# A change to a kernel

A Trainium2 kernel in Tile for eight cores. Each change is traced through the code before it is run; then its result is given, and at the end why.

## The inputs

From the reference program:

~~~python
kernel_name = 'mk_adj_preln_d4_adj_r2_86c03c'
~~~

The reference program's inputs, by name, type and shape, before any split over the cores:

~~~text
x: bfloat16 [4096, 64]
adj: bfloat16 [4096, 4096]
L0_gnn_t: bfloat16 [1]
L1_gnn_weight: bfloat16 [64, 64]
L2_gnn_W: bfloat16 [64, 64]
L2_gnn_b: bfloat16 [64]
L3_gnn_W_gat: bfloat16 [64, 64]
L3_gnn_a_gat: bfloat16 [128, 1]
L3_gnn_w_ih_e: bfloat16 [192, 128]
L3_gnn_w_hh_e: bfloat16 [192, 64]
L3_gnn_b_ih_e: bfloat16 [192]
L3_gnn_b_hh_e: bfloat16 [192]
L3_gnn_w_ih_n: bfloat16 [192, 64]
L3_gnn_w_hh_n: bfloat16 [192, 64]
L3_gnn_b_ih_n: bfloat16 [192]
L3_gnn_b_hh_n: bfloat16 [192]
~~~

## The kernel

This version passes the check below. Lines that stand in the diff are not repeated here, as marked.

~~~python
import concourse.bass as bass
from concourse import mybir
BF = mybir.dt.bfloat16
F32 = mybir.dt.float32
ALU = mybir.AluOpType
ACT = mybir.ActivationFunctionType
EPS = 1e-5
NEG = -9.0e15
ABSENT = 3.0e38
def input_shard_spec():
    ax = ("core_a", "core_b", "hbm")
    return {"adj": (ax, None), "x": (ax, None)}
def kernel(tc, ins, outs):
    nc = tc.nc
    V, S, G, T = nc.vector, nc.scalar, nc.gpsimd, nc.tensor
    adj, x, out = ins["adj"], ins["x"], outs[0]
    with (
        tc.sbuf_pool(name="sb", bufs=1) as sb,
        tc.psum_pool(name="ps", bufs=1) as pp,
# ... lines 20 to 75 stand in the diff
    ident = sb.tile([128, 128], BF, name="ident")
    V.memset(ident[:], 1.0)
# ... lines 78 to 215 stand in the diff
    rH = sb.tile([65, 2, 256], BF, name="rH")
# ... lines 217 to 376 stand in the diff
~~~

## The check

Each version is built for the chip and then run in the instruction-level simulator with its race detector on. The run must end, and the outputs must be finite and agree with the reference within bounds. A version can fail by a data race, a semaphore race, a deadlock, NaN or inf, wrong values, a read of memory that it has not written, or a refusal by the build. The simulator fills memory that was never written with NaN and refuses most reads of bytes that still belong to an earlier tile. Tile gives a tile its slot at its first write; tiles of one tag take their slots in the order in which the code first writes them, while other ready work may be reordered; a deadlock over slots is found when the kernel is built.

## Change 1, to the kernel above

~~~diff
--- before.py
+++ after.py
@@ -20,56 +20,57 @@
     ):
         def bank(i, shape, dt=F32, name="pk"):
             return pp.tile(shape, dt, name=name, tag=f"bank{i}")
-        h1g = sb.tile([128, 8, 512], BF, name="h1g")
+        h0g = sb.tile([128, 8, 256], BF, name="h0g")
+        h1g = sb.tile([128, 8, 256], BF, name="h1g")
         h2g = [sb.tile([128, 8, 128], BF, name=f"h2g{i}") for i in range(2)]
         h3g = [sb.tile([128, 8, 128], BF, name=f"h3g{i}") for i in range(2)]
-        og = sb.tile([128, 8, 256], BF, name="og")
+        og = [sb.tile([128, 8, 128], BF, name=f"og{i}") for i in range(2)]
         with tc.collective(
             replica_groups=[list(range(8))],
-            shared_outs=[h1g[:], h2g[0][:], h2g[1][:], h3g[0][:], h3g[1][:], og[:]],
-            sems=6,
+            shared_outs=[t[:] for t in (h0g, h1g, *h2g, *h3g, *og)],
+            sems=8,
         ) as cc:
-            _body(nc, tc, V, S, G, T, sb, bank, cc, ins, adj, x, out, h1g, h2g, h3g, og)
-def _body(nc, tc, V, S, G, T, sb, bank, cc, ins, adj, x, out, h1g, h2g, h3g, og):
+            _body(nc, tc, V, S, G, T, sb, bank, cc, ins, adj, x, out, h0g, h1g, h2g, h3g, og)
+SYNC = mybir.DependencyInfo(mybir.DependencyClass.Sync, mybir.DependencyReason.DATA)
+AX = mybir.AxisListType.X
+def _body(nc, tc, V, S, G, T, sb, bank, cc, ins, adj, x, out, h0g, h1g, h2g, h3g, og):
     pid = nc.sync.partition_id()
     x0 = sb.tile([128, 4, 64], BF, name="x0")
     nc.sync.dma_start(out=x0[:], in_=x[:, :].rearrange("(p t) f -> p t f", p=128))
-    nat = sb.tile([128, 4, 4096], BF, name="nat")
+    nat = [sb.tile([128, 8, 2, 512], BF, name=f"nat{i}") for i in range(2)]
     adj_v = adj[:, :].rearrange("(p m) c -> p m c", m=4)
-    def load_chunk(c):
-        nc.sync.dma_start(out=nat[:, :, 512 * c : 512 * (c + 1)], in_=adj_v[:, :, 512 * c : 512 * (c + 1)])
+    def load_chunk(i):
+        hf, r = divmod(i, 8)
+        return nc.sync.dma_start(out=nat[hf][:, r], in_=adj_v[:, 2 * hf : 2 * hf + 2, 512 * r : 512 * (r + 1)])
     w1 = sb.tile([128, 64], BF, name="w1")
     w2 = sb.tile([128, 64], BF, name="w2")
     b2 = sb.tile([128, 64], BF, name="b2")
     wg = sb.tile([128, 64], BF, name="wg")
     a12 = sb.tile([64, 2], BF, name="a12")
-    wie = sb.tile([96, 2, 2, 128], BF, name="wie")
+    wie = sb.tile([96, 2, 128], BF, name="wie")
     whe = sb.tile([96, 2, 64], BF, name="whe")
     win = sb.tile([96, 2, 64], BF, name="win")
     whn = sb.tile([96, 2, 64], BF, name="whn")
     bia = sb.tile([65, 4, 192], BF, name="bia")
     dg = sb.tile([128, 4], BF, name="dg")
-    for c in range(2):
+    EARLY = 6
+    for c in range(EARLY):
         load_chunk(c)
-    for half in (slice(0, 64), slice(64, 128)):
+    lo, hi = slice(0, 64), slice(64, 128)
+    for half in (lo, hi):
         nc.sync.dma_start(out=w1[half, :], in_=ins["L1_gnn_weight"][:, :])
+    late = [load_chunk(c) for c in range(EARLY, 16)]
+    for half in (lo, hi):
         nc.sync.dma_start(out=w2[half, :], in_=ins["L2_gnn_W"][:, :])
     nc.sync.dma_start(out=b2[:], in_=ins["L2_gnn_b"][:].partition_broadcast(128))
-    for c in range(2, 8):
-        load_chunk(c)
     with nc.allow_non_contiguous_dma(reason="diagonal and column vectors"):
         base = adj[:, :].flatten()[bass.ds(pid * 512, 511 * 4097 + 1)]
         diag = bass.AP(base.tensor, base.offset, [[4 * 4097, 128], [4097, 4]], runtime_checks=base.runtime_checks)
         nc.sync.dma_start(out=dg[:], in_=diag)
-        nc.sync.dma_start(out=a12[:, 0:1], in_=ins["L3_gnn_a_gat"][0:64, :])
-        nc.sync.dma_start(out=a12[:, 1:2], in_=ins["L3_gnn_a_gat"][64:128, :])
-    for half in (slice(0, 64), slice(64, 128)):
+        nc.sync.dma_start(out=a12[:], in_=ins["L3_gnn_a_gat"][:, :].rearrange("(i k) o -> k (i o)", i=2))
+    for half in (lo, hi):
         nc.sync.dma_start(out=wg[half, :], in_=ins["L3_gnn_W_gat"][:, :])
-    wv = ins["L3_gnn_w_ih_e"][:, :].rearrange("(g r) k -> r g k", r=96)
-    for i in range(2):
-        for d in range(2):
-            nc.sync.dma_start(out=wie[:, :, i, 64 * d : 64 * (d + 1)], in_=wv[:, :, 64 * i : 64 * (i + 1)])
-    for t, n in ((whe, "w_hh_e"), (win, "w_ih_n"), (whn, "w_hh_n")):
+    for t, n in ((wie, "w_ih_e"), (whe, "w_hh_e"), (win, "w_ih_n"), (whn, "w_hh_n")):
         nc.sync.dma_start(out=t[:], in_=ins["L3_gnn_" + n][:, :].rearrange("(g r) k -> r g k", r=96))
     for i, n in enumerate(("b_ih_e", "b_hh_e", "b_ih_n", "b_hh_n")):
         nc.sync.dma_start(out=bia[64:65, i, :], in_=ins["L3_gnn_" + n][:].unsqueeze(0))
@@ -78,138 +79,143 @@
     G.affine_select(out=ident[:], in_=ident[:], compare_op=ALU.is_equal, fill=0.0, base=0, pattern=[[-1, 128]], channel_multiplier=1)
     eps = sb.tile([128, 1], F32, name="eps")
     V.memset(eps[:], EPS)
+    ones = sb.tile([128, 128], BF, name="ones")
+    V.memset(ones[:], 1.0)
+    onesf = sb.tile([128, 1], F32, name="onesf")
+    V.memset(onesf[:], 1.0)
     xc = sb.tile([128, 4, 64], F32, name="xc")
     mu = sb.tile([128, 4], F32, name="mu")
-    junk = sb.tile([128, 4, 64], F32, name="junk")
-    ssq = sb.tile([128, 4], F32, name="ssq")
-    sd = sb.tile([128, 4], F32, name="sd")
-    rstd = sb.tile([128, 4], F32, name="rstd")
-    def norm_relu(src, dst, ms):
-        n = len(ms)
-        sl = slice(ms[0], ms[-1] + 1)
-        for m in ms:
-            V.scalar_tensor_tensor(out=junk[:, m, :], in0=src[:, m, :], scalar=1.0, in1=src[:, m, :], op0=ALU.mult, op1=ALU.mult, accum_out=ssq[:, m : m + 1])
-        S.activation(out=sd[:, sl], in_=ssq[:, sl], func=ACT.Sqrt, bias=eps[:], scale=1.0 / 64)
-        V.reciprocal(rstd[:, sl], sd[:, sl])
-        V.scalar_tensor_tensor(out=dst, in0=src[:, sl, :], scalar=0.0, in1=rstd[:, sl].unsqueeze(2).to_broadcast([128, n, 64]), op0=ALU.max, op1=ALU.mult)
-    def center(dst, src, mean):
-        V.tensor_reduce(out=mean, in_=src, axis=mybir.AxisListType.X, op=ALU.add)
-        V.tensor_scalar(out=mean, in0=mean, scalar1=1.0 / 64, scalar2=None, op0=ALU.mult)
-        V.tensor_tensor(out=dst, in0=src, in1=mean.unsqueeze(2).to_broadcast([128, 4, 64]), op=ALU.subtract)
+    def rows(hf):
+        return slice(2 * hf, 2 * hf + 2)
+    def norm_relu(tag, hf, dst):
+        sl = rows(hf)
+        junk = sb.tile([128, 2, 64], F32, name="junk" + tag)
+        ssq = sb.tile([128, 2], F32, name="ssq" + tag)
+        sd = sb.tile([128, 2], F32, name="sd" + tag)
+        rstd = sb.tile([128, 2], F32, name="rstd" + tag)
+        for j in range(2):
+            m = 2 * hf + j
+            V.scalar_tensor_tensor(out=junk[:, j, :], in0=xc[:, m, :], scalar=1.0, in1=xc[:, m, :], op0=ALU.mult, op1=ALU.mult, accum_out=ssq[:, j : j + 1])
+        S.activation(out=sd[:], in_=ssq[:], func=ACT.Sqrt, bias=eps[:], scale=1.0 / 64)
+        V.reciprocal(rstd[:], sd[:])
+        return V.scalar_tensor_tensor(out=dst, in0=xc[:, sl, :], scalar=0.0, in1=rstd[:].unsqueeze(2).to_broadcast([128, 2, 64]), op0=ALU.max, op1=ALU.mult)
+    def center(dst, src, total):
+        V.tensor_reduce(out=total, in_=src, axis=AX, op=ALU.add)
+        V.scalar_tensor_tensor(out=dst, in0=total.unsqueeze(2).to_broadcast([128, 2, 64]), scalar=-1.0 / 64, in1=src, op0=ALU.mult, op1=ALU.add)
+    def send(i, dst, src):
+        inc = cc.remote_dma_broadcast_einops(dst, src, remote_sem=cc.sems[i], repeat="R p f -> S p R f")
+        cc.wait_inc(cc.sems[i], inc, acquire=[dst])
     h0 = sb.tile([128, 4, 64], BF, name="h0")
+    h1 = sb.tile([128, 4, 64], BF, name="h1")
     xt = sb.tile([128, 4, 64], F32, name="xt")
-    mtmp = sb.tile([128, 4], F32, name="mtmp")
-    center(xc[:], x0[:], mtmp[:])
-    norm_relu(xc, h0[:], [0, 1, 2, 3])
-    V.scalar_tensor_tensor(out=xt[:], in0=h0[:], scalar=-0.1, in1=x0[:], op0=ALU.mult, op1=ALU.add)
-    center(xc[:], xt[:], mu[:])
-    h01 = sb.tile([128, 4, 128], BF, name="h01")
-    V.tensor_copy(h01[:, :, 0:64], h0[:])
-    norm_relu(xc, h01[:, :, 64:128], [0, 1, 2, 3])
-    inc = cc.remote_dma_broadcast_einops(h1g[:], h01[:].rearrange("p a b -> p (a b)"), remote_sem=cc.sems[0], repeat="R p f -> S p R f")
-    cc.wait_inc(cc.sems[0], inc, acquire=[h1g[:]])
-    hg01 = h1g[:].rearrange("p r (t f) -> p r t f", t=4)
-    aT = sb.tile([128, 8, 4, 512], BF, name="aT")
-    mP = sb.tile([128, 8, 4, 512], BF, name="mP")
-    mM = sb.tile([128, 8, 4, 512], BF, name="mM")
-    yT = [bank(0, [128, 256], name="yT1a"), bank(1, [128, 256], name="yT1b")]
-    def product(acc, mats, hs, halves, first, last, same=False):
-        for hf in halves:
-            n = len(hs)
-            for i, (r, t, h) in enumerate(hs):
-                for g in range(2):
-                    if len(mats) == 1 and (i % 2) != g:
-                        continue
-                    lo = i < 2 if len(mats) == 1 else i == 0
-                    hi = i >= n - 2 if len(mats) == 1 else i == n - 1
-                    T.matmul(
-                        acc[hf][64 * g : 64 * g + 64, :],
-                        lhsT=h,
-                        rhs=mats[g if len(mats) == 2 else 0][:, r, t, 256 * hf : 256 * hf + 256],
-                        start=first and lo,
-                        stop=last and hi,
-                    )
-    ev = 0
-    for r in range(8):
-        for tp in range(2):
-            pt = bank(2 + (2 * r + tp) % 4, [128, 2, 4, 128], BF, name="pt")
-            for t2 in range(2):
-                for m in range(4):
-                    T.transpose(pt[:, t2, m, :], nat[:, m, bass.ds(512 * r + 2 * tp + t2, 128, step=4)], ident[:])
-            dst = aT[:, r, 2 * tp : 2 * tp + 2, :].rearrange("p t (m q) -> p t m q", m=4)
-            if tp == 0:
-                V.tensor_copy(dst, pt[:])
-            else:
-                S.copy(dst, pt[:])
-        product(yT, [aT], [(r, t, hg01[:, r, t, 64:128]) for t in range(4)], (0, 1), r == 0, r == 7)
-    sgn = sb.tile([128, 4096], BF, name="sgn")
-    cS = sb.tile([128, 4], F32, name="cS")
-    cM = sb.tile([128, 4], F32, name="cM")
-    cnt = sb.tile([128, 4, 3], F32, name="cnt")
-    for m in range(4):
-        S.activation(out=sgn[:], in_=nat[:, m, :], func=ACT.Sign, accum_out=cS[:, m : m + 1])
-        V.tensor_scalar(out=sgn[:], in0=nat[:, m, :], scalar1=0.0, scalar2=0.0, op0=ALU.is_lt, op1=ALU.add, accum_out=cM[:, m : m + 1])
-    mN = sb.tile([128, 8, 4, 512], BF, name="mN", tag="nat")
-    for r in range(8):
-        V.tensor_scalar(out=mP[:, r], in0=aT[:, r], scalar1=0.0, scalar2=None, op0=ALU.is_gt)
-        V.tensor_scalar(out=mM[:, r], in0=aT[:, r], scalar1=0.0, scalar2=None, op0=ALU.is_lt)
-        V.tensor_scalar(out=mN[:, r], in0=aT[:, r], scalar1=0.0, scalar2=None, op0=ALU.min)
+    t0 = sb.tile([128, 4], F32, name="t0")
+    t1 = sb.tile([128, 4], F32, name="t1")
+    for hf in range(2):
+        center(xc[:, rows(hf), :], x0[:, rows(hf), :], t0[:, rows(hf)])
+    for hf in range(2):
+        norm_relu(f"0{hf}", hf, h0[:, rows(hf), :])
+    for hf in range(2):
+        sl = rows(hf)
+        V.scalar_tensor_tensor(out=xt[:, sl, :], in0=h0[:, sl, :], scalar=-0.1, in1=xc[:, sl, :], op0=ALU.mult, op1=ALU.add)
+        center(xc[:, sl, :], xt[:, sl, :], t1[:, sl])
+    for hf in range(2):
+        last = norm_relu(f"1{hf}", hf, h1[:, rows(hf), :])
+    send(0, h1g[:], h1[:].rearrange("p a b -> p (a b)"))
+    tc.add_manual_dep(late[0].ins, last.ins.name, SYNC, reason="the first all-gather goes ahead of the rest of adj")
+    for a, b in zip(late[1:], late[:-1]):
+        tc.add_manual_dep(a.ins, b.ins.name, mybir.DependencyInfo(mybir.DependencyClass.NoSync, mybir.DependencyReason.DATA), reason="load order")
+    G.tensor_tensor(out=mu[:], in0=t0[:], in1=t1[:], op=ALU.add)
+    G.tensor_scalar(out=mu[:], in0=mu[:], scalar1=1.0 / 64, scalar2=None, op0=ALU.mult)
+    def tiles(hg, rs=range(8), ts=range(4)):
+        return [(r, t, hg[:].rearrange("p r (t f) -> p r t f", f=64)[:, r, t, :]) for r in rs for t in ts]
+    def pieces(hg, pc):
+        return [(r, 2 * pc + t2, hg[pc][:, r, 64 * t2 : 64 * t2 + 64]) for r in range(8) for t2 in range(2)]
+    aT = [sb.tile([128, 8, 4, 256], BF, name=f"aT{i}") for i in range(2)]
+    mP = [sb.tile([128, 8, 4, 256], BF, name=f"mP{i}") for i in range(2)]
+    def product(acc, mat, hs, first, last):
+        n = len(hs)
+        for i, (r, t, h) in enumerate(hs):
+            g = i % 2
+            T.matmul(acc[64 * g : 64 * g + 64, :], lhsT=h, rhs=mat[:, r, t, :], start=first and i < 2, stop=last and i >= n - 2)
     def centered(w, name):
         wc = sb.tile([128, 65], BF, name=name)
         mn = sb.tile([128, 1], F32, name=name + "m")
-        V.tensor_reduce(out=mn[:], in_=w[:], axis=mybir.AxisListType.X, op=ALU.add)
-        V.tensor_scalar(out=mn[:], in0=mn[:], scalar1=1.0 / 64, scalar2=None, op0=ALU.mult)
-        V.tensor_scalar(out=wc[:, 0:64], in0=w[:], scalar1=mn[:], scalar2=None, op0=ALU.subtract)
-        V.tensor_copy(wc[:, 64:65], mn[:])
+        V.tensor_reduce(out=mn[:], in_=w[:], axis=AX, op=ALU.add)
+        G.tensor_scalar(out=mn[:], in0=mn[:], scalar1=1.0 / 64, scalar2=None, op0=ALU.mult)
+        G.tensor_scalar(out=wc[:, 0:64], in0=w[:], scalar1=mn[:], scalar2=None, op0=ALU.subtract)
+        G.tensor_copy(wc[:, 64:65], mn[:])
         return wc
     w1c = centered(w1, "w1c")
-    w2c = centered(w2, "w2c")
-    bc = sb.tile([128, 64], F32, name="bc")
-    bm = sb.tile([128, 1], F32, name="bm")
-    V.tensor_reduce(out=bm[:], in_=b2[:], axis=mybir.AxisListType.X, op=ALU.add)
-    V.tensor_scalar(out=bm[:], in0=bm[:], scalar1=1.0 / 64, scalar2=None, op0=ALU.mult)
-    V.tensor_scalar(out=bc[:], in0=b2[:], scalar1=bm[:], scalar2=None, op0=ALU.subtract)
-    yS = sb.tile([128, 512], BF, name="yS")
-    def dense_half(hf, yps, wc, hdst, zbank):
-        V.tensor_copy(yS[:, 256 * hf : 256 * hf + 256], yps[:])
-        z = bank(zbank, [128, 2, 65], name="z")
-        for j in range(2):
-            m = 2 * hf + j
-            T.matmul(z[:, j, :], lhsT=yS[:, 128 * m : 128 * m + 128], rhs=wc[:], start=True, stop=True)
-        sl = slice(2 * hf, 2 * hf + 2)
+    def dense_half(tag, hf, yps, wc, hdst):
+        ys = sb.tile([128, 256], BF, name="ys" + tag)
+        V.tensor_copy(ys[:], yps[:])
+        z = bank(6 + hf, [128, 2, 65], name="z")
+        for j in range(2):
+            T.matmul(z[:, j, :], lhsT=ys[:, 128 * j : 128 * j + 128], rhs=wc[:], start=True, stop=True)
+        sl = rows(hf)
         V.tensor_tensor(out=xc[:, sl, :], in0=xc[:, sl, :], in1=z[:, :, 0:64], op=ALU.add)
-        norm_relu(xc, hdst, [2 * hf, 2 * hf + 1])
+        norm_relu(tag, hf, hdst)
         V.tensor_tensor(out=mu[:, sl], in0=mu[:, sl], in1=z[:, :, 64], op=ALU.add)
     h2 = sb.tile([128, 4, 64], BF, name="h2")
-    for hf in range(2):
-        dense_half(hf, yT[hf], w1c, h2[:, 2 * hf : 2 * hf + 2, :], 6 + hf)
-        inc = cc.remote_dma_broadcast_einops(h2g[hf][:], h2[:, 2 * hf : 2 * hf + 2, :].rearrange("p a b -> p (a b)"), remote_sem=cc.sems[1 + hf], repeat="R p f -> S p R f")
-    for hf in range(2):
-        cc.wait_inc(cc.sems[1 + hf], inc, acquire=[h2g[hf][:]])
-    V.tensor_tensor(out=xc[:], in0=xc[:], in1=bc[:].unsqueeze(1).to_broadcast([128, 4, 64]), op=ALU.add)
-    def pieces(hg, pc):
-        return [(r, 2 * pc + t2, hg[pc][:, r, 64 * t2 : 64 * t2 + 64]) for r in range(8) for t2 in range(2)]
-    y0 = bank(2, [128, 4, 64], name="y0")
+    y1 = [bank(hf, [128, 256], name=f"y1{hf}") for hf in range(2)]
+    for hf in range(2):
+        for r in range(8):
+            pt = bank(4 + r % 2, [128, 4, 2, 128], BF, name="pt")
+            for t in range(4):
+                for j in range(2):
+                    T.transpose(pt[:, t, j, :], nat[hf][:, r, j, bass.ds(t, 128, step=4)], ident[:])
+            dst = aT[hf][:, r].rearrange("p t (m q) -> p t m q", m=2)
+            if r % 8 in (1, 3, 5):
+                S.copy(dst, pt[:])
+            else:
+                V.tensor_copy(dst, pt[:])
+        for r in range(8):
+            product(y1[hf], aT[hf], tiles(h1g, [r]), r == 0, r == 7)
+        dense_half(f"2{hf}", hf, y1[hf], w1c, h2[:, rows(hf), :])
+        send(1 + hf, h2g[hf][:], h2[:, rows(hf), :].rearrange("p a b -> p (a b)"))
+    w2c = centered(w2, "w2c")
+    bm = sb.tile([128, 1], F32, name="bm")
+    V.tensor_reduce(out=bm[:], in_=b2[:], axis=AX, op=ALU.add)
+    G.tensor_scalar(out=bm[:], in0=bm[:], scalar1=1.0 / 64, scalar2=None, op0=ALU.mult)
+    bc = sb.tile([128, 64], F32, name="bc")
+    G.tensor_scalar(out=bc[:], in0=b2[:], scalar1=bm[:], scalar2=None, op0=ALU.subtract)
+    for hf in range(2):
+        G.tensor_tensor(out=xc[:, rows(hf), :], in0=xc[:, rows(hf), :], in1=bc[:].unsqueeze(1).to_broadcast([128, 2, 64]), op=ALU.add)
+    send(7, h0g[:], h0[:].rearrange("p a b -> p (a b)"))
+    h3 = sb.tile([128, 4, 64], BF, name="h3")
+    y2 = [bank(2 + hf, [128, 256], name=f"y2{hf}") for hf in range(2)]
+    for hf in range(2):
+        product(y2[hf], aT[hf], pieces(h2g, 0), True, False)
+    for hf in range(2):
+        product(y2[hf], aT[hf], pieces(h2g, 1), False, True)
+        dense_half(f"3{hf}", hf, y2[hf], w2c, h3[:, rows(hf), :])
+        send(3 + hf, h3g[hf][:], h3[:, rows(hf), :].rearrange("p a b -> p (a b)"))
+    sgn = sb.tile([128, 4, 512], BF, name="sgn")
+    cS = sb.tile([128, 4, 2], F32, name="cS")
+    for hf in range(2):
+        for j in range(2):
+            for q in range(2):
+                S.activation(out=sgn[:], in_=nat[hf][:, 4 * q : 4 * q + 4, j, :], func=ACT.Sign, accum_out=cS[:, 2 * hf + j, q : q + 1])
+    tP = sb.tile([128, 2, 4], F32, name="tP")
+    for hf in range(2):
+        for q in range(4):
+            V.tensor_scalar(out=mP[hf][:, 2 * q : 2 * q + 2], in0=aT[hf][:, 2 * q : 2 * q + 2], scalar1=0.0, scalar2=0.0, op0=ALU.is_gt, op1=ALU.add, accum_out=tP[:, hf, q : q + 1])
+    tot = sb.tile([128, 3], F32, name="tot")
+    V.tensor_reduce(out=tot[:, 0:1], in_=tP[:].rearrange("p a b -> p (a b)"), axis=AX, op=ALU.add)
+    V.tensor_reduce(out=tot[:, 1:2], in_=cS[:].rearrange("p a b -> p (a b)"), axis=AX, op=ALU.add)
+    V.tensor_tensor(out=tot[:, 2:3], in0=tot[:, 0:1], in1=tot[:, 1:2], op=ALU.subtract)
+    pf = bank(4, [1, 1], name="pf")
+    T.matmul(pf[:], lhsT=tot[:, 2:3], rhs=onesf[:], start=True, stop=True)
+    flag = sb.tile([1, 1], mybir.dt.int32, name="flag")
+    V.tensor_copy(flag[:], pf[:])
+    y0 = bank(5, [128, 4, 64], name="y0")
     for m in range(4):
-        for r in range(8):
-            for t in range(4):
-                T.matmul(y0[:, m, :], lhsT=aT[:, r, t, 128 * m : 128 * m + 128], rhs=hg01[:, r, t, 0:64], start=(r == 0 and t == 0), stop=(r == 7 and t == 3))
+        for i, (r, t, h) in enumerate(tiles(h0g)):
+            T.matmul(y0[:, m, :], lhsT=aT[m // 2][:, r, t, 128 * (m % 2) : 128 * (m % 2) + 128], rhs=h, start=i == 0, stop=i == 31)
     s0 = sb.tile([128, 4], F32, name="s0")
+    junk0 = sb.tile([128, 4, 64], F32, name="junk0")
     for m in range(4):
-        V.scalar_tensor_tensor(out=junk[:, m, :], in0=y0[:, m, :], scalar=-0.01, in1=h0[:, m, :], op0=ALU.mult, op1=ALU.mult, accum_out=s0[:, m : m + 1])
-    yT = [bank(0, [128, 256], name="yT2a"), bank(1, [128, 256], name="yT2b")]
-    product(yT, [aT], pieces(h2g, 0), (0, 1), True, False)
-    product(yT, [aT], pieces(h2g, 1), (0, 1), False, True)
-    h3 = sb.tile([128, 4, 64], BF, name="h3")
-    for hf in range(2):
-        dense_half(hf, yT[hf], w2c, h3[:, 2 * hf : 2 * hf + 2, :], 6 + hf)
-        inc = cc.remote_dma_broadcast_einops(h3g[hf][:], h3[:, 2 * hf : 2 * hf + 2, :].rearrange("p a b -> p (a b)"), remote_sem=cc.sems[3 + hf], repeat="R p f -> S p R f")
-    for hf in range(2):
-        cc.wait_inc(cc.sems[3 + hf], inc, acquire=[h3g[hf][:]])
-    V.tensor_tensor(out=mu[:], in0=mu[:], in1=s0[:], op=ALU.add)
-    V.tensor_scalar(out=mu[:], in0=mu[:], scalar1=bm[:], scalar2=1.0, op0=ALU.add, op1=ALU.add)
-    xres = sb.tile([128, 4, 64], F32, name="xres")
-    V.tensor_tensor(out=xres[:], in0=xc[:], in1=mu[:].unsqueeze(2).to_broadcast([128, 4, 64]), op=ALU.add)
+        V.scalar_tensor_tensor(out=junk0[:, m, :], in0=y0[:, m, :], scalar=-0.01, in1=h0[:, m, :], op0=ALU.mult, op1=ALU.mult, accum_out=s0[:, m : m + 1])
     rP = sb.tile([128, 194], BF, name="rP")
     rM = sb.tile([128, 194], BF, name="rM")
     wcat = sb.tile([128, 192], BF, name="wcat")
@@ -217,160 +223,177 @@
     winT = sb.tile([64, 192], BF, name="winT")
     wgT = sb.tile([64, 128], BF, name="wgT")
     for i, rX in enumerate((rP, rM)):
-        ptw = bank(3, [128, 192], BF, name="ptw")
+        ptw = bank(4, [128, 192], BF, name="ptw")
         for g in range(2):
-            T.transpose(ptw[:, 96 * g : 96 * g + 96], wie[:, g, i, :], ident[0:96, 0:96])
-        V.tensor_copy(rX[:, 0:192], ptw[:])
+            T.transpose(ptw[:, 96 * g : 96 * g + 96], wie[:, g, 64 * i : 64 * i + 64].unsqueeze(1).to_broadcast([96, 2, 64]), ident[0:96, 0:96])
+        S.copy(rX[:, 0:192], ptw[:])
     ptw = bank(4, [64, 192], BF, name="ptw2")
     for g in range(2):
         T.transpose(ptw[:, 96 * g : 96 * g + 96], win[:, g, :], ident[0:96, 0:96])
-    V.tensor_copy(winT[:], ptw[:])
-    ptw = bank(5, [64, 128], BF, name="ptw3")
+    S.copy(winT[:], ptw[:])
+    ptw = bank(4, [64, 128], BF, name="ptw3")
     T.transpose(ptw[:], wg[:], ident[:])
-    V.tensor_copy(wgT[:], ptw[:])
-    V.memset(rH[:], 0.0)
+    S.copy(wgT[:], ptw[:])
+    G.memset(rH[:], 0.0)
     for i, w in enumerate((whe, whn)):
-        ptw = bank(3 + i, [64, 192], BF, name="ptw4")
+        ptw = bank(4, [64, 192], BF, name="ptw4")
         for g in range(2):
             T.transpose(ptw[:, 96 * g : 96 * g + 96], w[:, g, :], ident[0:96, 0:96])
-        V.tensor_copy(rH[0:64, i, 0:128], ptw[:, 0:128])
-        V.tensor_scalar(out=rH[0:64, i, 192:256], in0=ptw[:, 128:192], scalar1=0.5, scalar2=None, op0=ALU.mult)
-        V.tensor_tensor(out=rH[64:65, i, 0:128], in0=bia[64:65, 2 * i, 0:128], in1=bia[64:65, 2 * i + 1, 0:128], op=ALU.add)
-        V.tensor_copy(rH[64:65, i, 128:192], bia[64:65, 2 * i, 128:192])
-        V.tensor_scalar(out=rH[64:65, i, 192:256], in0=bia[64:65, 2 * i + 1, 128:192], scalar1=0.5, scalar2=None, op0=ALU.mult)
-    pw = bank(5, [128, 194], name="pw")
+        S.copy(rH[0:64, i, 0:128], ptw[:, 0:128])
+        S.mul(rH[0:64, i, 192:256], ptw[:, 128:192], 0.5)
+        G.tensor_tensor(out=rH[64:65, i, 0:128], in0=bia[64:65, 2 * i, 0:128], in1=bia[64:65, 2 * i + 1, 0:128], op=ALU.add)
+        G.tensor_copy(rH[64:65, i, 128:192], bia[64:65, 2 * i, 128:192])
+        G.tensor_scalar(out=rH[64:65, i, 192:256], in0=bia[64:65, 2 * i + 1, 128:192], scalar1=0.5, scalar2=None, op0=ALU.mult)
+    pw = bank(4, [128, 194], name="pw")
     T.matmul(pw[:, 0:192], lhsT=wgT[:], rhs=winT[:], start=True, stop=True)
     T.matmul(pw[:, 192:194], lhsT=wgT[:], rhs=a12[:], start=True, stop=True)
-    V.tensor_copy(wcat[:], pw[:, 0:192])
-    V.tensor_copy(rP[:, 192:194], pw[:, 192:194])
-    V.tensor_copy(rM[:, 192:193], pw[:, 193:194])
-    V.tensor_copy(rM[:, 193:194], pw[:, 192:193])
+    S.copy(wcat[:], pw[:, 0:192])
+    S.copy(rP[:, 192:194], pw[:, 192:194])
+    G.tensor_copy(rM[:, 192:193], rP[:, 193:194])
+    G.tensor_copy(rM[:, 193:194], rP[:, 192:193])
+    dgf = sb.tile([128, 4], F32, name="dgf")
+    G.tensor_copy(dgf[:], dg[:])
+    dS = [sb.tile([128, 4], F32, name=f"dS{i}") for i in range(4)]
+    G.tensor_scalar(out=dS[0][:], in0=dgf[:], scalar1=0.0, scalar2=-1.0, op0=ALU.is_gt, op1=ALU.mult)
+    G.tensor_scalar(out=dS[1][:], in0=dgf[:], scalar1=-1.0, scalar2=None, op0=ALU.mult)
+    G.tensor_scalar(out=dS[2][:], in0=dgf[:], scalar1=0.0, scalar2=-1.0, op0=ALU.is_lt, op1=ALU.mult)
+    G.tensor_scalar(out=dS[3][:], in0=dgf[:], scalar1=0.0, scalar2=-1.0, op0=ALU.min, op1=ALU.mult)
+    dI = sb.tile([128, 4, 4, 128], BF, name="dI")
+    for i in range(4):
+        for m in range(4):
+            G.tensor_scalar(out=dI[:, i, m, :], in0=ident[:], scalar1=dS[i][:, m : m + 1], scalar2=None, op0=ALU.mult)
+    G.tensor_tensor(out=mu[:], in0=mu[:], in1=s0[:], op=ALU.add)
+    G.tensor_scalar(out=mu[:], in0=mu[:], scalar1=bm[:], scalar2=1.0, op0=ALU.add, op1=ALU.add)
+    d2 = sb.tile([128, 4], F32, name="d2")
+    G.tensor_scalar(out=d2[:], in0=dgf[:], scalar1=0.5, scalar2=None, op0=ALU.mult)
+    xres = sb.tile([128, 4, 64], F32, name="xres")
+    d2h = sb.tile([128, 4, 64], F32, name="d2h")
+    G.tensor_tensor(out=xres[:], in0=xc[:], in1=mu[:].unsqueeze(2).to_broadcast([128, 4, 64]), op=ALU.add)
+    G.tensor_tensor(out=d2h[:], in0=h3[:], in1=d2[:].unsqueeze(2).to_broadcast([128, 4, 64]), op=ALU.mult)
+    G.tensor_tensor(out=xres[:], in0=xres[:], in1=d2h[:], op=ALU.add)
+    G.tensor_tensor(out=xres[:], in0=xres[:], in1=d2h[:], op=ALU.add)
+    mtS = [sb.tile([128, 256], BF, name=f"mtS{i}") for i in range(2)]
+    ntS = [sb.tile([128, 256], BF, name=f"ntS{i}") for i in range(2)]
+    cN = sb.tile([128, 4], F32, name="cN")
+    for t in (*mtS, *ntS, cN):
+        G.memset(t[:], 0.0)
+    def diag_fix(acc, i, hf):
+        for j in range(2):
+            m = 2 * hf + j
+            T.matmul(acc[0:64, 128 * j : 128 * j + 128], lhsT=h3[:, m, :], rhs=dI[:, i, m, :], start=False, stop=False)
+    def signed_product(b0, mats, i, name):
+        acc = [bank(b0 + hf, [128, 256], name=f"{name}{hf}") for hf in range(2)]
+        for hf in range(2):
+            product(acc[hf], mats[hf], pieces(h3g, 0), True, False)
+            diag_fix(acc[hf], i, hf)
+        for hf in range(2):
+            product(acc[hf], mats[hf], pieces(h3g, 1), False, True)
+        return acc
+    neg = nc.values_load(flag[:], min_val=0, max_val=1 << 22)
+    mX = [sb.tile([128, 8, 4, 256], BF, name=f"mX{i}") for i in range(2)]
+    with tc.If(neg > 0):
+        for m in range(4):
+            V.tensor_scalar(out=mX[0][:, 0:4].rearrange("p a b c -> p (a b c)").rearrange("p (a c) -> p a c", a=8), in0=nat[m // 2][:, :, m % 2, :], scalar1=0.0, scalar2=0.0, op0=ALU.is_lt, op1=ALU.add, accum_out=cN[:, m : m + 1])
+        for op, i, dst, b0 in ((ALU.is_lt, 2, mtS, 0), (ALU.min, 3, ntS, 2)):
+            for hf in range(2):
+                V.tensor_scalar(out=mX[hf][:], in0=aT[hf][:], scalar1=0.0, scalar2=None, op0=op)
+            acc = signed_product(b0, mX, i, f"neg{i}")
+            for hf in range(2):
+                V.tensor_copy(dst[hf][:], acc[hf][:])
+    cnt = sb.tile([128, 4, 3], F32, name="cnt")
+    cT = sb.tile([128, 4], F32, name="cT")
+    G.tensor_tensor(out=cT[:], in0=cS[:, :, 0], in1=cS[:, :, 1], op=ALU.add)
+    G.tensor_tensor(out=cT[:], in0=cT[:], in1=cN[:], op=ALU.add)
+    G.tensor_tensor(out=cnt[:, :, 0], in0=cT[:], in1=dS[0][:], op=ALU.add)
+    G.tensor_tensor(out=cnt[:, :, 1], in0=cN[:], in1=dS[2][:], op=ALU.add)
+    G.tensor_tensor(out=cT[:], in0=cnt[:, :, 0], in1=cnt[:, :, 1], op=ALU.add)
+    G.tensor_scalar(out=cnt[:, :, 2], in0=cT[:], scalar1=-1.0, scalar2=4096.0, op0=ALU.mult, op1=ALU.add)
+    has = sb.tile([128, 4, 3], F32, name="has")
+    off = sb.tile([128, 4, 3], F32, name="off")
+    ev3 = sb.tile([128, 4, 3], F32, name="ev3")
+    G.tensor_scalar(out=has[:], in0=cnt[:], scalar1=0.0, scalar2=None, op0=ALU.is_gt)
+    G.tensor_scalar(out=off[:], in0=has[:], scalar1=-1.0, scalar2=ABSENT, op0=ALU.add, op1=ALU.mult)
+    G.memset(ev3[:], NEG)
     h3T = sb.tile([65, 512], BF, name="h3T")
-    V.memset(h3T[64:65, :], 1.0)
+    G.memset(h3T[64:65, :], 1.0)
     pth = bank(4, [64, 512], BF, name="pth")
     for m in range(4):
         T.transpose(pth[:, 128 * m : 128 * m + 128], h3[:, m, :], ident[:])
     V.tensor_copy(h3T[0:64, :], pth[:])
-    dgf = sb.tile([128, 4], F32, name="dgf")
-    V.tensor_copy(dgf[:], dg[:])
-    dP = sb.tile([128, 4], F32, name="dP")
-    dM = sb.tile([128, 4], F32, name="dM")
-    dN = sb.tile([128, 4], F32, name="dN")
-    V.tensor_scalar(out=dP[:], in0=dgf[:], scalar1=0.0, scalar2=-1.0, op0=ALU.is_gt, op1=ALU.mult)
-    V.tensor_scalar(out=dM[:], in0=dgf[:], scalar1=0.0, scalar2=-1.0, op0=ALU.is_lt, op1=ALU.mult)
-    V.tensor_scalar(out=dN[:], in0=dgf[:], scalar1=0.0, scalar2=-1.0, op0=ALU.min, op1=ALU.mult)
-    dA = sb.tile([128, 4], F32, name="dA")
-    V.tensor_scalar(out=dA[:], in0=dgf[:], scalar1=-1.0, scalar2=None, op0=ALU.mult)
-    dI = sb.tile([128, 4, 4, 128], BF, name="dI")
-    for i, dd in enumerate((dP, dM, dA, dN)):
-        for m in range(4):
-            V.tensor_scalar(out=dI[:, i, m, :], in0=ident[:], scalar1=dd[:, m : m + 1], scalar2=None, op0=ALU.mult)
-    V.tensor_tensor(out=cnt[:, :, 1], in0=cM[:], in1=dM[:], op=ALU.add)
-    V.tensor_tensor(out=cS[:], in0=cS[:], in1=cM[:], op=ALU.add)
-    V.tensor_tensor(out=cnt[:, :, 0], in0=cS[:], in1=dP[:], op=ALU.add)
-    V.tensor_tensor(out=cnt[:, :, 2], in0=cnt[:, :, 0], in1=cnt[:, :, 1], op=ALU.add)
-    V.tensor_scalar(out=cnt[:, :, 2], in0=cnt[:, :, 2], scalar1=-1.0, scalar2=4096.0, op0=ALU.mult, op1=ALU.add)
-    has = sb.tile([128, 4, 3], F32, name="has")
-    off = sb.tile([128, 4, 3], F32, name="off")
-    V.tensor_scalar(out=has[:], in0=cnt[:], scalar1=0.0, scalar2=None, op0=ALU.is_gt)
-    V.tensor_scalar(out=off[:], in0=has[:], scalar1=-1.0, scalar2=ABSENT, op0=ALU.add, op1=ALU.mult)
-    ev3 = sb.tile([128, 4, 3], F32, name="ev3")
-    V.memset(ev3[:], NEG)
-    def diag_fix(acc, g, i, hf):
+    aP = signed_product(0, mP, 0, "aP")
+    pS = [sb.tile([128, 256], BF, name=f"pS{hf}") for hf in range(2)]
+    for hf in range(2):
+        V.tensor_copy(pS[hf][:], aP[hf][:])
+    gE = [bank(4 + hf, [128, 2, 256], name=f"gE{hf}") for hf in range(2)]
+    gN = [bank(6 + hf, [128, 2, 256], name=f"gN{hf}") for hf in range(2)]
+    pe = bank(0, [128, 4, 2], name="pe")
+    for hf in range(2):
         for j in range(2):
             m = 2 * hf + j
-            T.matmul(acc[hf][64 * g : 64 * g + 64, 128 * j : 128 * j + 128], lhsT=h3[:, m, :], rhs=dI[:, i, m, :], start=False, stop=False)
-    def signed_products(b0, mats, ds, name):
-        acc = [bank(b0, [128, 256], name=name + "a"), bank(b0 + 1, [128, 256], name=name + "b")]
-        product(acc, mats, pieces(h3g, 0), (0, 1), True, False)
-        for hf in range(2):
-            for g in range(2):
-                diag_fix(acc, g, ds[g], hf)
-        product(acc, mats, pieces(h3g, 1), (0, 1), False, True)
-        return acc
-    aPM = signed_products(0, [mP, mM], (0, 1), "aPM")
-    pmS = sb.tile([128, 512], BF, name="pmS")
-    for hf in range(2):
-        V.tensor_copy(pmS[:, 256 * hf : 256 * hf + 256], aPM[hf][:])
-    rPM = sb.tile([128, 194], BF, name="rPM")
-    V.tensor_copy(rPM[0:64, :], rP[0:64, :])
-    V.tensor_copy(rPM[64:128, :], rM[64:128, :])
-    gE = [bank(2, [128, 2, 256], name="gEa"), bank(3, [128, 2, 256], name="gEb")]
-    pe = bank(4, [128, 4, 2], name="pe")
-    gH = sb.tile([128, 4, 256], F32, name="gH")
-    for m in range(4):
-        lh = h3T[:, 128 * m : 128 * m + 128]
-        lp = pmS[:, 128 * m : 128 * m + 128]
-        T.matmul(gE[m // 2][:, m % 2, :], lhsT=lh, rhs=rH[:, 0, :], start=True, stop=False)
-        T.matmul(gE[m // 2][:, m % 2, 0:192], lhsT=lp, rhs=rPM[:, 0:192], start=False, stop=True)
-        T.matmul(pe[:, m, :], lhsT=lp, rhs=rPM[:, 192:194], start=True, stop=True)
-    for hf in range(2):
-        gh = bank(5, [128, 2, 256], name="gh")
-        for j in range(2):
-            m = 2 * hf + j
-            T.matmul(gh[:, j, :], lhsT=h3T[:, 128 * m : 128 * m + 128], rhs=rH[:, 1, :], start=True, stop=True)
-        V.tensor_copy(gH[:, 2 * hf : 2 * hf + 2, :], gh[:])
+            q = slice(128 * j, 128 * j + 128)
+            lh = h3T[:, 128 * m : 128 * m + 128]
+            T.matmul(gE[hf][:, j, :], lhsT=lh, rhs=rH[:, 0, :], start=True, stop=False)
+            T.matmul(gE[hf][:, j, 0:192], lhsT=pS[hf][:, q], rhs=rP[:, 0:192], start=False, stop=False)
+            T.matmul(gE[hf][:, j, 0:192], lhsT=mtS[hf][:, q], rhs=rM[:, 0:192], start=False, stop=True)
+            T.matmul(pe[:, m, :], lhsT=pS[hf][:, q], rhs=rP[:, 192:194], start=True, stop=False)
+            T.matmul(pe[:, m, :], lhsT=mtS[hf][:, q], rhs=rM[:, 192:194], start=False, stop=True)
     esb = sb.tile([128, 4, 2], F32, name="esb")
     V.tensor_copy(esb[:], pe[:])
     V.scalar_tensor_tensor(out=ev3[:, :, 0:2], in0=esb[:], scalar=0.2, in1=esb[:], op0=ALU.mult, op1=ALU.max)
     V.tensor_tensor(out=ev3[:], in0=ev3[:], in1=has[:], op=ALU.mult)
     V.tensor_tensor(out=ev3[:], in0=ev3[:], in1=off[:], op=ALU.add)
     mx = sb.tile([128, 4], F32, name="mx")
-    V.tensor_reduce(out=mx[:], in_=ev3[:], axis=mybir.AxisListType.X, op=ALU.max)
+    V.tensor_reduce(out=mx[:], in_=ev3[:], axis=AX, op=ALU.max)
     V.tensor_tensor(out=ev3[:], in0=ev3[:], in1=mx[:].unsqueeze(2).to_broadcast([128, 4, 3]), op=ALU.subtract)
     S.activation(out=ev3[:], in_=ev3[:], func=ACT.Exp)
     zz = sb.tile([128, 4, 3], F32, name="zz")
     V.tensor_tensor(out=zz[:], in0=ev3[:], in1=cnt[:], op=ALU.mult)
     zs = sb.tile([128, 4], F32, name="zs")
-    V.tensor_reduce(out=zs[:], in_=zz[:], axis=mybir.AxisListType.X, op=ALU.add)
+    V.tensor_reduce(out=zs[:], in_=zz[:], axis=AX, op=ALU.add)
     V.reciprocal(zs[:], zs[:])
-    pw2 = sb.tile([128, 4, 2], F32, name="pw2")
-    V.tensor_tensor(out=pw2[:], in0=ev3[:, :, 0:2], in1=zs[:].unsqueeze(2).to_broadcast([128, 4, 2]), op=ALU.mult)
-    dpm = sb.tile([128, 4], F32, name="dpm")
-    V.tensor_tensor(out=dpm[:], in0=pw2[:, :, 1], in1=pw2[:, :, 0], op=ALU.subtract)
-    aAN = signed_products(0, [aT, mN], (2, 3), "aAN")
-    anS = sb.tile([128, 512], BF, name="anS")
-    for hf in range(2):
-        V.tensor_copy(anS[:, 256 * hf : 256 * hf + 256], aAN[hf][:])
-    gA = sb.tile([128, 4, 192], F32, name="gA")
-    for hf in range(2):
-        ga = bank(6, [128, 2, 192], name="ga")
-        gn = bank(7, [128, 2, 192], name="gn")
+    pq = sb.tile([128, 4, 2], F32, name="pq")
+    V.tensor_tensor(out=pq[:], in0=ev3[:, :, 0:2], in1=zs[:].unsqueeze(2).to_broadcast([128, 4, 2]), op=ALU.mult)
+    V.tensor_tensor(out=pq[:, :, 1], in0=pq[:, :, 1], in1=pq[:, :, 0], op=ALU.subtract)
+    pd = sb.tile([128, 2, 4, 128], BF, name="pd")
+    pB = sb.tile([128, 2, 512], F32, name="pB")
+    for i in range(2):
+        pb = bank(i, [128, 512], name=f"pb{i}")
+        for m in range(4):
+            V.tensor_scalar(out=pd[:, i, m, :], in0=ident[:], scalar1=pq[:, m, i : i + 1], scalar2=None, op0=ALU.mult)
+            T.matmul(pb[:, 128 * m : 128 * m + 128], lhsT=ones[:], rhs=pd[:, i, m, :], start=True, stop=True)
+        S.copy(pB[:, i, :], pb[:])
+    aA = signed_product(2, aT, 1, "aA")
+    for hf in range(2):
+        V.tensor_tensor(out=ntS[hf][:], in0=ntS[hf][:], in1=pB[:, 1, 256 * hf : 256 * hf + 256], op=ALU.mult)
         for j in range(2):
             m = 2 * hf + j
-            T.matmul(ga[:, j, :], lhsT=anS[0:64, 128 * m : 128 * m + 128], rhs=wcat[0:64, :], start=True, stop=True)
-            T.matmul(gn[:, j, :], lhsT=anS[64:128, 128 * m : 128 * m + 128], rhs=wcat[64:128, :], start=True, stop=True)
-        for j in range(2):
-            m = 2 * hf + j
-            V.scalar_tensor_tensor(out=gA[:, m, :], in0=ga[:, j, :], scalar=pw2[:, m, 0:1], in1=gH[:, m, 0:192], op0=ALU.mult, op1=ALU.add)
-            V.scalar_tensor_tensor(out=gA[:, m, :], in0=gn[:, j, :], scalar=dpm[:, m : m + 1], in1=gA[:, m, :], op0=ALU.mult, op1=ALU.add)
-    def gru(rz, inn, hn, ms, acc, tag):
-        n = len(ms)
-        sl = slice(ms[0], ms[-1] + 1)
-        d3 = dgf[:, sl].unsqueeze(2).to_broadcast([128, n, 64])
-        tz = sb.tile([128, n, 128], F32, name="tz" + tag)
-        nn = sb.tile([128, n, 64], F32, name="nn" + tag)
-        za = sb.tile([128, n, 64], F32, name="za" + tag)
-        zb = sb.tile([128, n, 64], F32, name="zb" + tag)
-        S.activation(out=tz[:], in_=rz, func=ACT.Tanh, scale=0.5)
-        V.scalar_tensor_tensor(out=nn[:], in0=tz[:, :, 0:64], scalar=1.0, in1=hn, op0=ALU.add, op1=ALU.mult)
-        V.tensor_tensor(out=nn[:], in0=nn[:], in1=inn, op=ALU.add)
+            T.matmul(gN[hf][:, j, :], lhsT=h3T[:, 128 * m : 128 * m + 128], rhs=rH[:, 1, :], start=True, stop=False)
+            T.matmul(gN[hf][:, j, 0:192], lhsT=ntS[hf][:, 128 * j : 128 * j + 128], rhs=wcat[:], start=False, stop=False)
+    ob = sb.tile([128, 4, 64], BF, name="ob")
+    def cell(g, hf, acc, tag):
+        sl = rows(hf)
+        tr = sb.tile([128, 2, 64], F32, name="tr" + tag)
+        tz = sb.tile([128, 2, 64], F32, name="tz" + tag)
+        nn = sb.tile([128, 2, 64], F32, name="nn" + tag)
+        za = sb.tile([128, 2, 64], F32, name="za" + tag)
+        zb = sb.tile([128, 2, 64], F32, name="zb" + tag)
+        S.activation(out=tr[:], in_=g[:, :, 0:64], func=ACT.Tanh, scale=0.5)
+        S.activation(out=tz[:], in_=g[:, :, 64:128], func=ACT.Tanh, scale=0.5)
+        V.scalar_tensor_tensor(out=nn[:], in0=tr[:], scalar=1.0, in1=g[:, :, 192:256], op0=ALU.add, op1=ALU.mult)
+        V.tensor_tensor(out=nn[:], in0=nn[:], in1=g[:, :, 128:192], op=ALU.add)
         S.activation(out=nn[:], in_=nn[:], func=ACT.Tanh)
-        V.tensor_scalar(out=zb[:], in0=tz[:, :, 64:128], scalar1=0.5, scalar2=0.5, op0=ALU.mult, op1=ALU.add)
-        V.tensor_scalar(out=za[:], in0=tz[:, :, 64:128], scalar1=-0.5, scalar2=0.5, op0=ALU.mult, op1=ALU.add)
-        V.tensor_tensor(out=zb[:], in0=zb[:], in1=h3[:, sl, :], op=ALU.mult)
-        V.tensor_tensor(out=zb[:], in0=zb[:], in1=d3, op=ALU.mult)
+        V.scalar_tensor_tensor(out=za[:], in0=tz[:], scalar=1.0, in1=d2[:, sl].unsqueeze(2).to_broadcast([128, 2, 64]), op0=ALU.subtract, op1=ALU.mult)
+        V.tensor_tensor(out=zb[:], in0=tz[:], in1=d2h[:, sl, :], op=ALU.mult)
         V.tensor_tensor(out=zb[:], in0=zb[:], in1=xres[:, sl, :], op=ALU.add)
-        V.tensor_tensor(out=za[:], in0=za[:], in1=d3, op=ALU.mult)
         V.tensor_tensor(out=nn[:], in0=nn[:], in1=za[:], op=ALU.mult)
-        V.tensor_tensor(out=acc, in0=nn[:], in1=zb[:], op=ALU.add)
-    ob = sb.tile([128, 4, 64], BF, name="ob")
-    for hf in range(2):
-        sl = slice(2 * hf, 2 * hf + 2)
-        gru(gE[hf][:, :, 0:128], gE[hf][:, :, 128:192], gE[hf][:, :, 192:256], [2 * hf, 2 * hf + 1], xres[:, sl, :], f"e{hf}")
-    for hf in range(2):
-        sl = slice(2 * hf, 2 * hf + 2)
-        gru(gA[:, sl, 0:128], gA[:, sl, 128:192], gH[:, sl, 192:256], [2 * hf, 2 * hf + 1], ob[:, sl, :], f"n{hf}")
-    inc = cc.remote_dma_broadcast_einops(og[:], ob[:].rearrange("p a b -> p (a b)"), remote_sem=cc.sems[5], repeat="R p f -> S p R f")
-    cc.wait_inc(cc.sems[5], inc, acquire=[og[:]])
-    nc.sync.dma_start(out=out[:, :].rearrange("(r p t) f -> p r (t f)", r=8, p=128), in_=og[:])
+        V.tensor_tensor(out=acc, in0=zb[:], in1=nn[:], op=ALU.subtract)
+    for hf in range(2):
+        cell(gE[hf], hf, xres[:, rows(hf), :], f"e{hf}")
+    for hf in range(2):
+        uS = sb.tile([128, 256], BF, name=f"uS{hf}")
+        V.tensor_tensor(out=uS[:], in0=aA[hf][:], in1=pB[:, 0, 256 * hf : 256 * hf + 256], op=ALU.mult)
+        for j in range(2):
+            T.matmul(gN[hf][:, j, 0:192], lhsT=uS[:, 128 * j : 128 * j + 128], rhs=wcat[:], start=False, stop=True)
+        cell(gN[hf], hf, ob[:, rows(hf), :], f"n{hf}")
+        send(5 + hf, og[hf][:], ob[:, rows(hf), :].rearrange("p a b -> p (a b)"))
+        nc.sync.dma_start(out=out[:, :].rearrange("(r p u t) f -> u p r (t f)", r=8, p=128, u=2)[hf], in_=og[hf][:])
~~~

### Trace

1. Hunks in order.
 - Collective buffers: `h1g` is cut to 256 columns, `h0g` is new, `og` is split in two, and there are eight sems.
 - Loads: `nat` becomes two tiles, with 6 early and 10 late chunks. `a12` and `wie` are loaded in one DMA each, and w2, b2 and the rest follow the late chunks.
 - Norms: temporaries are per call, `send` joins broadcast and wait, and a manual dependency runs from `last` to `late[0]`.
 - Products: `aT`, `mP` and `mX` are split by half. y1 uses banks 0/1, y2 banks 2/3, `pt` banks 4/5, z banks 6/7.
 - Counts: `tP`, `cS`, `tot` and `flag` drive a runtime `If`.
 - Weights: all `ptw` tiles go to bank 4, and GpSimd takes small work.
 - Tail: gE in banks 4/5, gN in banks 6/7, pe and pb in 0/1, aA in 2/3. `cell` replaces `gru`, and two output sends finish.

2. Loads. For i=0, hf=0 and r=0; for i=9, hf=1 and r=1; for i=15, hf=1 and r=7. `nat[hf][:, r]` is [128,2,512], and the source `adj_v[:, 2*hf:2*hf+2, 512*r:...]` has the same shape. All 16 chunks are written once.

3. Can `late[0]` waiting on a later instruction close a cycle? `last` needs `xc`, `ssq` and `rstd`, which come from x0 and `eps`. The x0 load is issued before any chunk. No late chunk feeds `last`, and the edges among `late` run forward. No cycle.

4. Semaphores. The sends use indices 0, 1, 2, 7, 3, 4, 5 and 6, each once, against `sems=8`. Each wait follows its own broadcast with that call's `inc`, and acquires the buffer read next. No two waits share an increment.

5. Mean arithmetic. `center` gives src − total/64. The second norm starts from `xc`, so its total lacks the first mean; `mu` is (t0+t1)/64, which restores it.

6. First product. For hf=0, r=0, `pt` [128,4,2,128] bf16 is 2048 bytes, one bank; banks alternate 4, 5. `product` uses g = i % 2, with starts at i=0 on partitions 0–63 and i=1 on 64–127. These are separate quadrants, so neither start clears the other. In y2 the second call has first=False, so it adds.

7. z, y0 and pe. z j=0 is complete before j=1 starts and is never added to again. y0 finishes 32 matmuls for one m before the next m. pe does two per m, in order. The Trainium skill's PSUM page says a starting matmul clears written bits over the whole 2 KiB bank in the quadrants it writes, not the data. Finished groups therefore keep their values.

8. Flag. sum(tP) is the positive count P, sum(cS) is P − N, and the difference is N. The counts are small enough for fp32. `cN` is zeroed before the `If`. `mX[0][:, 0:4]` holds 4096 elements, viewed as [128,8,512], matching the `nat` slice.

9. Weight transposes. `wie[:, g, 64*i:64*i+64].unsqueeze(1).to_broadcast([96, 2, 64])` presents 128 columns, and the output is [128,96]. The copies put the same 64 rows in both halves, as the doubled load did. Whether the builder objects to this form is not shown. GpSimd's new operands, among them `rP`, `rM`, `dgf`, `s0` and `xc`, are all SBUF, so its lack of PSUM access is respected.

10. Slots. gE takes banks 4/5 after `pth` and y0 are consumed. gN takes 6/7 after both z tiles. pe takes 0 after aP is copied to `pS`, and pb0 takes 0 after `esb`. aA takes 2/3. No earlier tile waits on a later one in its bank.

11. Space. nat, aT, mP and mX are 32 KiB each, 128 KiB together. The gather buffers are 20 KiB: `h0g` and `h1g` 4 each, six of 2. The remaining tiles are a few KiB each at most and together about 52 KiB, so the total of about 200 KiB fits in the about 208 KiB.

12. gE. For j=0: start over 256 columns, then two adds on 0:192. Only then does j=1 start. Its clear hits columns whose group is complete. Sound.

13. gN. `gN[hf]` is [128,2,256] fp32, 2048 bytes: both j share one bank, and the outputs cover all four quadrants. The loop issues:
 - j=0: `lhsT=h3T..., rhs=rH[:, 1, :], start=True, stop=False`, then `ntS` onto columns 0–191 with start=False;
 - j=1: the same pair, beginning again with `start=True`.
 The group for j=0 is still open, because its last term comes from `uS` in the later loop.

14. Does the j=1 start reach j=0's bits? Its zero region is the whole bank in the quadrants it writes, and it writes all 128 partitions. So bits for columns 0–255 are cleared while their data stay. The next TensorE write there is `T.matmul(gN[hf][:, j, 0:192], lhsT=uS..., start=False, stop=True)` with j=0. With bits clear, that write overwrites.

15. Is anything between them restoring the bits? Only `ntS` for j=1 falls there, at columns 256–447. `pB` products and `cell` are on VectorE and ScalarE, which do not change the bits. Nothing sets them again. If the scheduler swapped the two j groups, the other j would lose instead.

16. Consequence. For m=0 and m=2, gate columns 0–191 hold only `uS @ wcat`. The recurrent part (`w_hh_n` on h3), the r and z biases, the input bias and the negative part are gone. Columns 192–255 keep their values. For m=1 and m=3 the sum is right. `cell(gN[hf], ...)` then forms r, z and n from truncated sums: finite and wrong for half of the rows.

17. Size. `cell` scales both its terms by `d2`, half of adj's diagonal, so the visible error depends on that diagonal against the residual. The input generator and bounds are left out, so small diagonals or a large residual could hide it.

18. `cell` algebra. d·z·h is d2h + tz·d2h; `xres` received d2h twice, once per cell. `za` is (tz−1)·d2 and the final subtract gives the right sign.

19. Weighing. No cycle, semaphore fault, unwritten read or space fault appears. The lost accumulation in gN is certain whichever j order is taken, and on the chip it raises no error. The broadcast transpose is a lesser, unsettled risk. The forecast is wrong values, with doubt over whether the bounds expose them.

Verdict before the run: it gives wrong values (chance of passing: 30 in 100).

### Result

The version was refused by the build.

~~~text
AssertionError: matmul: the stationary operand (lhsT) lowers to [[256, 96], [0, 2], [1, 64]], which must be a [K, M] pattern with exactly one free dimension (got 3 dims including the partition dim); slice or rearrange lhsT so its free dims merge (the compiler back end: "RHS AP can only have one free dimension")
~~~

## Trying a fix

Step 9 left this form open. The message's [256, 96] is the row pitch of `wie` with 96 partitions, [0, 2] the step-0 dimension from `to_broadcast([96, 2, 64])`, and [1, 64] the slice: three dims, while lhsT may have one free dimension. A step of 0 cannot merge with the 64 columns. The change's cut of `wie` to [96, 2, 128] set it off. One repair is to supply 128 adjacent columns holding the 64 twice. Copies into a doubled tile `wid` do so, keep the single DMA and return to the lhsT form that passed. No other printed lhsT repeats columns. The refusal also hid the fault of step 14, mended here: only the j=0 start may clear a bank of `gN`, and j=1 then finds its bits clear and overwrites. The stop moves to the last j.

~~~diff
--- before.py
+++ after.py
@@ -223,8 +223,11 @@
     winT = sb.tile([64, 192], BF, name="winT")
     wgT = sb.tile([64, 128], BF, name="wgT")
+    wid = sb.tile([96, 2, 2, 128], BF, name="wid")
     for i, rX in enumerate((rP, rM)):
+        for d in range(2):
+            G.tensor_copy(wid[:, :, i, 64 * d : 64 * d + 64], wie[:, :, 64 * i : 64 * i + 64])
         ptw = bank(4, [128, 192], BF, name="ptw")
         for g in range(2):
-            T.transpose(ptw[:, 96 * g : 96 * g + 96], wie[:, g, 64 * i : 64 * i + 64].unsqueeze(1).to_broadcast([96, 2, 64]), ident[0:96, 0:96])
+            T.transpose(ptw[:, 96 * g : 96 * g + 96], wid[:, g, i, :], ident[0:96, 0:96])
         S.copy(rX[:, 0:192], ptw[:])
     ptw = bank(4, [64, 192], BF, name="ptw2")
@@ -368,5 +371,5 @@
         for j in range(2):
             m = 2 * hf + j
-            T.matmul(gN[hf][:, j, :], lhsT=h3T[:, 128 * m : 128 * m + 128], rhs=rH[:, 1, :], start=True, stop=False)
+            T.matmul(gN[hf][:, j, :], lhsT=h3T[:, 128 * m : 128 * m + 128], rhs=rH[:, 1, :], start=j == 0, stop=False)
             T.matmul(gN[hf][:, j, 0:192], lhsT=ntS[hf][:, 128 * j : 128 * j + 128], rhs=wcat[:], start=False, stop=False)
     ob = sb.tile([128, 4, 64], BF, name="ob")
@@ -394,5 +397,5 @@
         V.tensor_tensor(out=uS[:], in0=aA[hf][:], in1=pB[:, 0, 256 * hf : 256 * hf + 256], op=ALU.mult)
         for j in range(2):
-            T.matmul(gN[hf][:, j, 0:192], lhsT=uS[:, 128 * j : 128 * j + 128], rhs=wcat[:], start=False, stop=True)
+            T.matmul(gN[hf][:, j, 0:192], lhsT=uS[:, 128 * j : 128 * j + 128], rhs=wcat[:], start=False, stop=j == 1)
         cell(gN[hf], hf, ob[:, rows(hf), :], f"n{hf}")
         send(5 + hf, og[hf][:], ob[:, rows(hf), :].rearrange("p a b -> p (a b)"))
~~~

Each stationary operand of the `w_ih_e` transposes is now a contiguous run of 128 columns in `wid`, and no start falls inside an open `gN` group. `wid` adds 1 KiB per partition, which still fits, and its copies stay in SBUF. The new start rule needs j=0 to be issued first, as the code has it. The remaining risk is another fault behind the refusal, in the runtime `If`, the manual dependencies or the sends, none of which has run yet. Chance of passing: 72 in 100.

The patched version passed the check.

The pass confirms that the doubled tile satisfies the build. The patched version was not run on a chip. It cures the refusal and gives up only the direct read of `wie`, at the cost of four GpSimd copies. Doubling at the load would also serve. The `gN` hunks were never run alone, so the pass does not prove that they were needed. Their case rests on steps 13 to 16.

## Why change 1 failed

The rule that decides the case is the message's own: a stationary operand is "a [K, M] pattern with exactly one free dimension". Two free dims of more than one element each merge only when the outer step equals the inner step times the inner count. Before the change, separate DMAs stored both halves of each 128-column run, so each transpose read one run with step 1.

On a chip. The build refuses this version, so no program exists and nothing reaches a chip.

The trace in hindsight. Step 9 reached the deciding line and left it open. It counted "128 columns" and then said "Whether the builder objects to this form is not shown", without lowering the operand to steps and counts. Doing so from the printed shape of `wie` would have shown a step of 0 that cannot merge, on the operand that a transpose loads as stationary. The removed lines hinted at it: the old load stored the duplicate that the broadcast only describes. Step 19 then ranked this below the `gN` loss, though a refusal by the build comes before any value.

The `gN` finding of steps 13 to 16 follows the Trainium skill's PSUM page and holds by the code, but no run shows its wrong values: the failing version never got that far, and the patched version already had it mended.

To carry over. When a change replaces a stored duplicate with a broadcast view as the data of a TensorE transpose or the `lhsT` of a matmul, write out its steps and counts: a step of 0 beside a real column dim does not merge into the single free dimension that the builder demands.
